# A change to a kernel

A Trainium2 kernel in raw Bass. Each change is traced through the code before it is run; then its result is given, and at the end why.

## The kernel

This version passes the check below. Parts that the changes do not touch are left out, as marked.

~~~python
import concourse.bass as bass
from concourse import mybir
from contextlib import ExitStack
def cross_attention_moe_kernel(
    nc: bass.Bass,
    x: bass.AP,
    ctx: bass.AP,
    ctx_t: bass.AP,
    mask: bass.AP,
    gate_t: bass.AP,
    w13: bass.AP,
    w2ab: bass.AP,
    w2c: bass.AP,
    out: bass.AP,
):
# ... lines 16 to 24 left out
    P = 128
    B, S, D = x.shape
    M = ctx.shape[1]
    E = gate_t.shape[2]
    UNITS = w13.shape[0]
    I = w13.shape[3] // 2
    KD = D // P
    SHARED = UNITS - E
    K = 6
    CAP = 128
    N = B * S
    SCALE = float(D) ** -0.5
    EPS = 1e-5
    BIG = 1e30
    HUGE = 3.0e38
    IC = [(0, P), (P, P), (2 * P, I - 2 * P)]
    RAW = 4
    JOBS = E + B
# ... lines 43 to 45 left out
    assert S == P and M == P and CAP == P and SHARED == 2 and E == 4 * B and JOBS % TURN == 0
    es = ExitStack()
    with es:
        def sb(name, shape, dt=F32):
            return es.enter_context(nc.sbuf_tensor(name, shape, dt))
        def bank(name):
            return es.enter_context(nc.psum_tensor(name, [P, 512], F32))
        def sem(name):
            return es.enter_context(nc.semaphore(name))
        tokens = nc.dram_tensor("tokens", [N + CAP, D], F32, kind="Internal").ap()
        total = nc.dram_tensor("total", [N + CAP, D], F32, kind="Internal").ap()
        table = nc.dram_tensor("slot_table", [CAP * E, 2], I32, kind="Internal").ap()
        def weights(tag):
            return (sb(f"w13h_{tag}", [P, KD * 2 * I], F32R), sb(f"w13l_{tag}", [P, KD * 2 * I], F32R),
                    sb(f"w2h_{tag}", [P, 3 * D], F32R), sb(f"w2l_{tag}", [P, 3 * D], F32R))
        ident = sb("ident", [P, P])
        before = sb("before", [P, P], BF16)
        ones = sb("ones", [P, P], BF16)
        valid = sb("valid", [P, B])
# ... lines 65 to 67 left out
        ids = sb("ids", [P, B], I32)
        raw13 = [sb(f"raw13_{r}", [P, KD * 2 * I]) for r in range(RAW)]
        raw2 = [sb(f"raw2_{r}", [P, 3 * D]) for r in range(RAW)]
        x_in = [sb(f"x_in{p}", [P, D]) for p in range(2)]
        c_in = [sb(f"c_in{p}", [P, D]) for p in range(2)]
        xe = [*x_in, *c_in, sb("xe4", [P, D])]
        tTh = sb("tTh", [P, D], F32R)
        tTl = sb("tTl", [P, D], F32R)
        act = sb("act", [P, I])
        h = sb("h", [P, I])
        hTh = sb("hTh", [P, 3 * P], F32R)
        hTl = sb("hTl", [P, 3 * P], F32R)
        y = [sb(f"y{p}", [P, D]) for p in range(2)]
        tabs = sb("tabs", [P, E, 2], I32)
        from5 = sb("from5", [P, RING], I32)
        to5 = sb("to5", [P, RING], I32)
        gate5 = sb("gate5", [P, RING])
        st1 = sb("st1", [P, 6])
# ... lines 86 to 91 stand in the diff
        rval = sb("rval", [P, 1])
        st2 = sb("st2", [P, 6])
        ag2 = sb("ag2", [P, 2])
        ve2 = sb("ve2", [P, 1])
        rs2 = sb("rs2", [P, 1])
        top8 = sb("top8", [P, 8])
        idx8 = sb("idx8", [P, 8], U32)
        ntop = sb("ntop", [P, 1])
        etop = sb("etop", [P, 8])
        elog = sb("elog", [P, E])
        esum = sb("esum", [P, 1])
        einv = sb("einv", [P, 1])
        posx = sb("posx", [P, E])
        taken = sb("taken", [P, E])
# ... lines 106 to 111 stand in the diff
            def sba(name, shape, dt=F32):
                return es_a.enter_context(nc.sbuf_tensor(name, shape, dt))
            maskf = sba("maskf", [P, B, M])
            maskb = sba("maskb", [P, B * M], U8)
            ct_in = [sba(f"ct_in{p}", [P, D]) for p in range(2)]
            x2n = [sba(f"x2n_{p}", [P, D]) for p in range(2)]
# ... lines 118 to 124 stand in the diff
            pT = sba("pT", [P, P])
            graw = sba("graw", [P, KD * E])
            gh = sba("gh", [P, KD * E], F32R)
            gl = sba("gl", [P, KD * E], F32R)
            dflt = sba("dflt", [P, E, 2], I32)
            oh = sba("oh", [P, K, E], BF16)
            ohp = sba("ohp", [P, K, E])
        w_even = weights("even")
        w_by = [w_even, w_odd]
        zeros = xe[4]
        UP = [[bank(f"up1_{p}"), bank(f"up3_{p}")] for p in range(2)]
        HT = bank("hT_ps")
        YB = bank("y_ps")
        TB = bank("tT_ps")
        AT = bank("attention_ps")
# ... lines 140 to 144 left out
        mask_ready = sem("mask_ready")
        gateh_ready = sem("gateh_ready")
        gatel_ready = sem("gatel_ready")
        x_ld = [sem(f"x_ld{p}") for p in range(2)]
        c_ld = [sem(f"c_ld{p}") for p in range(2)]
        raw13_in = [sem(f"raw13_in{r}") for r in range(RAW)]
        raw2_in = [sem(f"raw2_in{r}") for r in range(RAW)]
        wh13 = sem("wh13")
        wl13 = sem("wl13")
        wh2 = sem("wh2")
# ... lines 155 to 160 stand in the diff
        xnT_ready = sem("xnT_ready")
        scores_done = sem("scores_done")
        soft_link = sem("soft_link")
        soft_ready = sem("soft_ready")
        probs_ready = sem("probs_ready")
        pT_done = sem("pT_done")
        pT_ready = sem("pT_ready")
        read_done = sem("read_done")
        x2_ready = sem("x2_ready")
        ln2_link = sem("ln2_link")
# ... lines 171 to 182 left out
        pos_read = sem("pos_read")
        slot_link = sem("slot_link")
# ... lines 185 to 196 left out
        sum_ready = sem("sum_ready")
        tok_st = [sem(f"tok_st{p}") for p in range(2)]
        sum_st = [sem(f"sum_st{p}") for p in range(2)]
# ... lines 200 to 218 left out
        def even_odd(eng, first, pairs, step):
            with eng.Fori(0, pairs) as g:
                for j in range(2):
                    step(g * 2 + (first + j), (first + j) % 2, g + (first + j) // 2)
# ... lines 223 to 239 left out
                    self.chunk = g * 2 + i // 5
                    self.w = w_stay
        def by_turns(eng, step):
            for i in range(TURN):
                step(0, i)
            with eng.Fori(1, TURNS - 1) as g:
                for i in range(TURN):
                    step(g, i)
            for i in range(TURN):
# ... lines 249 to 254 stand in the diff
        def _(sp):
            def load_chunk(c, p):
                sp.dma_start(x_in[p][:, :], x[c]).then_inc(x_ld[p], 16)
                sp.dma_start(ct_in[p][:, :].rearrange("p (k m) -> p k m", k=KD), ctx_t[c]).then_inc(c_ld[p], 16)
                sp.dma_start(c_in[p][:, :], ctx[c]).then_inc(c_ld[p], 16)
            def load_unit13(w, r):
                sp.dma_start(raw13[r][:, :].rearrange("p (k i) -> p k i", k=KD), w13[w]).then_inc(raw13_in[r], 16)
            def load_unit2(w, r):
                sp.dma_start(raw2[r][:, 0:2 * D].rearrange("p (c n) -> p c n", c=2), w2ab[w]).then_inc(raw2_in[r], 16)
                sp.dma_start(raw2[r][0:IC[2][1], 2 * D:3 * D], w2c[w]).then_inc(raw2_in[r], 16)
            def reload_unit(w, r, use):
                r1, use1 = (r - 1) % RAW, use - (r == 0)
                sp.wait_ge(wl13, w * 2 - 6)
                sp.wait_ge(raw13_in[r1], use1 * 16 + 16)
                load_unit13(w, r)
                sp.wait_ge(wl2, w * 2 - 6)
                sp.wait_ge(raw2_in[r1], use1 * 32 + 32)
                load_unit2(w, r)
            def store_total(c, p):
# ... lines 274 to 285 stand in the diff
            load_chunk(1, 1)
            for w in range(RAW):
                load_unit13(w, w)
                load_unit2(w, w)
            step(0, 0, 0)
            step(1, 1, 0)
            reload_unit(4, 0, 1)
            step(2, 0, 1)
            reload_unit(5, 1, 1)
            even_odd(sp, 3, (B - 6) // 2, step)
# ... lines 296 to 301 stand in the diff
            with sp.Fori(0, (UNITS - 6) // RAW) as g:
                for j in range(RAW):
                    reload_unit(g * RAW + (6 + j), (6 + j) % RAW, g + (6 + j) // RAW)
            sp.wait_ge(added, 16 * JOBS)
            sp.dma_start(out.rearrange("b s d -> (b s) d"), total[0:N, :]).then_inc(out_st, 16)
            sp.wait_ge(out_st, 16)
        @block.gpsimd
        def _(pool):
            n = [0]
# ... lines 311 to 320 left out
            made(pool.iota(ids[:, :], pattern=[[P, B]], base=0, channel_multiplier=1))
# ... lines 322 to 324 left out
            made(pool.affine_select(out=before[:, :], in_=before[:, :], compare_op=ALU.is_gt, fill=0.0,
                                    base=0, pattern=[[1, P]], channel_multiplier=-1))
            made(pool.iota(dflt[:, :, 0], pattern=[[0, E]], base=N, channel_multiplier=1))
            pool.wait_ge(const_step, n[0])
            pool.sem_inc(const_ready, 1)
            pool.dma_start(table.rearrange("(p e) two -> p (e two)", p=P),
                           dflt[:, :, :].rearrange("p e two -> p (e two)")).then_inc(table_init, 16)
            pool.dma_start(tokens[N:N + CAP, :], zeros[:, :]).then_inc(rows_init, 16)
            pool.dma_start(total[N:N + CAP, :], zeros[:, :]).then_inc(rows_init, 16)
# ... lines 334 to 339 stand in the diff
                        out=table[:, :], out_offset=bass.IndirectOffsetOnAxis(ap=slot[p][:, k:k + 1], axis=0),
                        in_=vals[p][:, k, :], in_offset=None,
                        bounds_check=CAP * E - 1, oob_is_err=False).then_inc(table_st[p], 16)
            def slots_store(s, p):
                pool.wait_ge(vals_ready, s + 1)
                settled(pool)
# ... lines 346 to 356 stand in the diff
            step(B - 1, 1, B // 2 - 1, ahead=False)
            def rows_of(j, into, link):
                src = tabs[:, bass.ds(j.e, 1), 0] if j.expert else ids[:, bass.ds(j.chunk, 1)]
                pool.tensor_copy(into[:, j.q:j.q + 1], src).then_inc(link, 1)
            def gather(j):
                rows_of(j, from5, from_link)
                pool.wait_ge(from_link, j.n + 1)
                settled(pool)
                pool.indirect_dma_start(
                    out=xe[j.q][:, :], out_offset=None, in_=tokens[:, :],
                    in_offset=bass.IndirectOffsetOnAxis(ap=from5[:, j.q:j.q + 1], axis=0),
                    bounds_check=N + CAP - 1, oob_is_err=True).then_inc(xe_in[j.q], 16)
            def slots_of(j):
                rows_of(j, to5, gate_link)
                if j.expert:
                    ins = pool.tensor_copy(gate5[:, j.q:j.q + 1], tabs[:, bass.ds(j.e, 1), 1].bitcast(F32))
# ... lines 373 to 375 left out
            def scatter(j):
                pool.wait_ge(gate_link, j.n + 1)
                pool.wait_ge(by_ready, j.n + 1)
                settled(pool)
                pool.indirect_dma_start(
                    out=total[:, :], out_offset=bass.IndirectOffsetOnAxis(ap=to5[:, j.q:j.q + 1], axis=0),
                    in_=y[j.p][:, :], in_offset=None,
                    bounds_check=N + CAP - 1, oob_is_err=True, compute_op=ALU.add).then_inc(added, 16)
            pool.wait_ge(tok_st[0], 16)
            pool.wait_ge(x2_ready, B - 1)
            gather(Job(0, 0))
            slots_store(B - 1, 1)
            for p in range(2):
                pool.wait_ge(table_st[p], 16 * K * B // 2)
# ... lines 390 to 392 left out
            pool.wait_ge(x2_ready, B)
# ... lines 394 to 400 left out
            def job(g, i):
                j = Job(g, i)
                last_turn = isinstance(g, int) and g == TURNS - 1
                if not (last_turn and i + RING >= TURN):
                    pool.wait_ge(bxT_done, j.n + 1)
                    settled(pool)
                    gather(Job(g, i + RING))
                if after(j.n, 1):
                    if after(j.n, 2):
# ... lines 410 to 416 stand in the diff
            by_turns(pool, job)
            pool.wait_ge(added, 16 * (JOBS - 1))
            scatter(Job(TURNS - 1, TURN - 1))
            pool.wait_ge(added, 16 * JOBS)
        @block.scalar
        def _(ac):
            def split13(w, r, use, halves=(0, 1)):
                if 0 in halves:
                    ac.wait_ge(raw13_in[r], use * 16 + 16)
                n = KD * I
                for a in halves:
                    ac.activation(w[0][:, a * n:(a + 1) * n], raw13[r][:, a * n:(a + 1) * n],
                                  ACT.Copy).then_inc(wh13, 1)
            def split2(w, r, use):
                ac.wait_ge(raw2_in[r], use * 32 + 32)
                ac.activation(w[2][:, 0:2 * D], raw2[r][:, 0:2 * D], ACT.Copy).then_inc(wh2, 1)
                ac.activation(w[2][0:IC[2][1], 2 * D:3 * D], raw2[r][0:IC[2][1], 2 * D:3 * D],
                              ACT.Copy).then_inc(wh2, 1)
            def hi_of_hT(done, at, freed, free_at, ready):
# ... lines 436 to 438 left out
                ac.activation(hTh[:, 0:2 * P], HT[:, 0:2 * P], ACT.Copy)
                ac.activation(hTh[0:IC[2][1], 2 * P:3 * P], HT[0:IC[2][1], 2 * P:3 * P], ACT.Copy).then_inc(ready, 1)
            def tanh(s, p):
                ac.wait_ge(up_done, s + 1)
                if after(s, 1):
                    ac.wait_ge(gated_link, s)
                ac.activation(act[:, :], UP[p][0][:, 0:I], ACT.Tanh, scale=0.5).then_inc(tanh_ready, 1)
            def shared_hT(s):
                hi_of_hT(hT_done, s + 1, down_done, s if after(s, 1) else None, hTh_ready)
            def copy_xnT(c, first=False):
                ac.wait_ge(xnT_done, c + 1)
# ... lines 450 to 486 stand in the diff
            step(1, 1, 0)
            step(2, 0, 1)
            split13(w_stay, 1, 0)
            split2(w_stay, 1, 0)
            even_odd(ac, 3, (B - 4) // 2, step)
            step(B - 1, 1, B // 2 - 1, ahead=False)
            step(B, 0, B // 2, attend=False, ahead=False)
            def silu(j):
                ac.wait_ge(bup_done, j.n + 1)
                if after(j.n, 1):
                    ac.wait_ge(bh_ready, j.n)
                ac.activation(act[:, :], UP[j.p][0][:, 0:I], ACT.Silu).then_inc(bsilu_ready, 1)
            def hi_of_x(j):
                ac.wait_ge(bxT_done, j.n + 1)
                if after(j.n, 1):
                    ac.wait_ge(bup_done, j.n)
                ac.activation(tTh[:, :], TB[:, :], ACT.Copy).then_inc(bxTh_ready, 1)
            def weigh(j):
                ac.wait_ge(bdown_done, j.n + 1)
                ac.wait_ge(gates_ready, j.n + 1)
# ... lines 507 to 513 stand in the diff
                    if after(j.n, 3):
                        ac.wait_ge(bup_done, j.w_freed)
                    elif j.n == 2:
                        ac.wait_ge(up_done, B)
                    else:
                        ac.wait_ge(tT_done, B)
                        for p in range(2):
                            ac.wait_ge(tok_st[p], 16 * B // 2)
                split13(j.w, j.r, j.r_use, halves)
            def split2_of(j):
                if after(j.n, 3):
                    ac.wait_ge(bdown_done, j.w_freed)
                elif j.n == 2:
                    ac.wait_ge(down_done, B)
                else:
                    ac.wait_ge(sum_ready, B)
# ... lines 530 to 532 left out
            def job(g, i):
                j, prev, nxt = Job(g, i), Job(g, i - 1), Job(g, i + 1)
                first = isinstance(g, int) and j.n == 0
                last = isinstance(g, int) and j.n == JOBS - 1
                if not first:
                    hi_of_hT(bhT_done, j.n, bdown_done if after(j.n, 2) else down_done,
                             j.n - 1 if after(j.n, 2) else B, bhTh_ready)
                    if prev.expert:
                        split2_of(prev)
                if not last and nxt.expert:
                    split13_of(nxt, (0,))
                silu(j)
                if not last:
                    if not first:
# ... lines 547 to 549 left out
                    if first:
                        hi_of_x(nxt)
                if not first:
                    weigh(prev)
            hi_of_x(Job(0, 0))
            shared_hT(B - 1)
# ... lines 556 to 561 left out
        def _(ve):
            class Links:
                def __init__(self, s, n, step):
                    self.s, self.n, self.base, self.k = s, n, step * n, 0
                def done(self, ins):
                    ins.then_inc(self.s, 1)
                    self.k += 1
                    assert self.k <= self.n
                def wait(self):
                    ve.wait_ge(self.s, self.base + self.k)
            def split13(w, r, at, halves=(0, 1)):
                n = KD * I
                for a in halves:
                    ve.wait_ge(wh13, at + (a + 1))
                    ve.tensor_tensor(w[1][:, a * n:(a + 1) * n], raw13[r][:, a * n:(a + 1) * n],
                                     w[0][:, a * n:(a + 1) * n].bitcast(F32), ALU.subtract).then_inc(wl13, 1)
            def split2(w, r, at):
                parts = [(P, 0, 2 * D), (IC[2][1], 2 * D, 3 * D)]
                for a, (rows, lo, hi) in enumerate(parts):
                    ve.wait_ge(wh2, at + (a + 1))
                    ve.tensor_tensor(w[3][0:rows, lo:hi], raw2[r][0:rows, lo:hi],
                                     w[2][0:rows, lo:hi].bitcast(F32), ALU.subtract).then_inc(wl2, 1)
            def lo_of_hT(hi_ready, at, ready):
                ve.wait_ge(hi_ready, at)
                ve.tensor_tensor(hTl[:, 0:2 * P], HT[:, 0:2 * P], hTh[:, 0:2 * P].bitcast(F32), ALU.subtract)
                n = IC[2][1]
                ve.tensor_tensor(hTl[0:n, 2 * P:3 * P], HT[0:n, 2 * P:3 * P], hTh[0:n, 2 * P:3 * P].bitcast(F32),
                                 ALU.subtract).then_inc(ready, 1)
            def lo_of_x(hi_ready, at, ready):
                ve.wait_ge(hi_ready, at)
                ve.tensor_tensor(tTl[:, :], TB[:, :], tTh[:, :].bitcast(F32), ALU.subtract).then_inc(ready, 1)
            def norm_stats(c, src, st, ag, vv, link, ready):
                ln = Links(link, 2, c)
                ln.done(ve.bn_stats(st[:, :], src))
                ln.wait()
                settled(ve)
                ln.done(ve.bn_aggr(ag[:, :], st[:, :]))
                ln.wait()
                ve.tensor_scalar(vv[:, :], ag[:, 1:2], EPS, None, ALU.add).then_inc(ready, 1)
# ... lines 601 to 624 stand in the diff
                    ve.wait_ge(pos_read, s * 2)
                ve.scalar_tensor_tensor(posx[:, :], BE, float(E), taken[:, :], ALU.mult,
                                        ALU.add).then_inc(pos_read, 1)
                ve.wait_ge(pos_read, s * 2 + 1)
                ve.scalar_tensor_tensor(taken[:, :], ALL, float(E), taken[:, :], ALU.mult,
# ... lines 630 to 724 stand in the diff
            ve.tensor_reduce(valid[:, :], maskf[:, :, :], AX.X, ALU.max).then_inc(mask_ready, 1)
            ve.wait_ge(const_ready, 1)
            ve.tensor_copy(eio[:, :], eio_i[:, :]).then_inc(mask_ready, 1)
            ve.tensor_copy(taken[:, :], eio_i[:, :]).then_inc(mask_ready, 1)
# ... lines 729 to 744 stand in the diff
                    ve.wait_ge(bhT_done, j.n)
                else:
                    ve.wait_ge(hT_done, B)
                ve.tensor_tensor(h[:, :], act[:, :], UP[j.p][1][:, 0:I], ALU.mult).then_inc(bh_ready, 1)
            def job(g, i):
                j, prev, nxt = Job(g, i), Job(g, i - 1), Job(g, i + 1)
                first = isinstance(g, int) and j.n == 0
                last = isinstance(g, int) and j.n == JOBS - 1
                if not first:
                    lo_of_hT(bhTh_ready, j.n, bhTl_ready)
                    if prev.expert:
                        split2(prev.w, prev.r, (prev.e + 2) * 2)
# ... lines 757 to 763 stand in the diff
                        lo_of_x(bxTh_ready, j.n + 2, bxTl_ready)
                    if nxt.expert:
# ... lines 766 to 771 stand in the diff
            end = Job(TURNS - 1, TURN - 1)
            lo_of_hT(bhTh_ready, JOBS, bhTl_ready)
            split2(end.w, end.r, (end.e + 2) * 2)
        @block.tensor
        def _(pe):
            def transpose4(dst, src):
                for k in range(KD):
                    last = pe.transpose(dst[:, k * P:(k + 1) * P], src[:, k * P:(k + 1) * P], ident[:, :])
                return last
            def transpose_h():
                for j, (lo, n) in enumerate(IC):
                    last = pe.transpose(HT[0:n, j * P:(j + 1) * P], h[:, lo:lo + n], ident[:, :])
                return last
            def up(w, banks, first=0, last=KD):
                for k in range(first, last):
                    for a, b in ((tTh, w[0]), (tTh, w[1]), (tTl, w[0])):
                        for v in range(2):
                            o = (2 * k + v) * I
                            ins = pe.matmul(banks[v][:, 0:I], a[:, k * P:(k + 1) * P], b[:, o:o + I],
                                            start=(k == 0 and a is tTh and b is w[0]),
                                            stop=(k == KD - 1 and a is tTl))
                return ins
            def down(w):
                for j, (lo, n) in enumerate(IC):
                    for a, b in ((hTh, w[2]), (hTh, w[3]), (hTl, w[2])):
                        last = pe.matmul(YB[:, :], a[0:n, j * P:(j + 1) * P], b[0:n, j * D:(j + 1) * D],
                                         start=(j == 0 and a is hTh and b is w[2]),
                                         stop=(j == 2 and a is hTl))
                return last
            def count(dst, sel):
                for k in range(K):
                    last = pe.matmul(dst, sel[:, :], oh[:, k, :], start=(k == 0), stop=(k == K - 1))
                return last
            def shared_hT(s):
                pe.wait_ge(h_ready, s + 1)
                if after(s, 1):
                    pe.wait_ge(hTl_ready, s)
                transpose_h().then_inc(hT_done, 1)
            def shared_down(s):
                pe.wait_ge(hTl_ready, s + 1)
                if after(s, 1):
                    pe.wait_ge(sum_ready, s)
                else:
                    pe.wait_ge(wl2, 2)
                down(w_odd).then_inc(down_done, 1)
            def transpose_xn(c):
                pe.wait_ge(xn_ready, c + 1)
# ... lines 819 to 833 stand in the diff
                        for a, b in ((tTh, gh), (tTh, gl), (tTl, gh)):
# ... lines 835 to 842 stand in the diff
                if shared:
                    if after(s, 2):
                        pe.wait_ge(h_ready, s - 1)
                    elif s == 0:
                        pe.wait_ge(wl13, 1)
                    up(w_odd, UP[1 - p], 0, 1)
                if attend:
                    pe.wait_ge(pT_ready, c + 1)
                    pe.matmul(AT[:, :], pT[:, :], c_in[p][:, :], start=True, stop=True).then_inc(read_done, 1)
                if shared:
                    pe.wait_ge(oh_ready, s + 1)
# ... lines 854 to 862 stand in the diff
                    up(w_odd, UP[1 - p], 2, 3)
                if ahead:
# ... lines 865 to 877 stand in the diff
            step(2, 0, 1)
            even_odd(pe, 3, (B - 4) // 2, step)
            step(B - 1, 1, B // 2 - 1, ahead=False)
            step(B, 0, B // 2, attend=False, ahead=False)
            def transpose_x(j):
                pe.wait_ge(xe_in[j.q], j.q_use * 16 + 16)
                transpose4(TB, xe[j.q]).then_inc(bxT_done, 1)
            def job_up(j):
                pe.wait_ge(bxTl_ready, j.n + 1)
                if after(j.n, 2):
# ... lines 888 to 892 left out
                up(j.w, UP[j.p], 0, KD // 2)
                if j.expert:
                    pe.wait_ge(wl13, (j.e + 2) * 2 + 2)
                up(j.w, UP[j.p], KD // 2, KD).then_inc(bup_done, 1)
            def job_down(j):
# ... lines 898 to 900 left out
                if after(j.n, 1):
                    pe.wait_ge(by_ready, j.n)
                else:
                    pe.wait_ge(sum_ready, B)
# ... lines 905 to 908 left out
            def job(g, i):
                j, prev, nxt = Job(g, i), Job(g, i - 1), Job(g, i + 1)
                job_up(j)
                if isinstance(g, int) and j.n == 0:
                    shared_down(B - 1)
                    job_hT(j)
                    transpose_x(nxt)
                    return
                if not (isinstance(g, int) and j.n == JOBS - 1):
                    transpose_x(nxt)
                job_down(prev)
# ... lines 920 to 926 stand in the diff
            job_down(Job(TURNS - 1, TURN - 1))
def kernel(**inputs):
    import numpy as _np
    import concourse.bacc as _bacc
    from concourse import mybir as _mybir
    from concourse.bass_utils import run_bass_kernel_spmd as _run
    x = _np.ascontiguousarray(inputs["x"])
    ctx = _np.ascontiguousarray(inputs["ctx_2048"])
    mask = _np.ascontiguousarray(inputs["mask_BxS2_bk0"])
    gate_w, w1, w2, w3, sw1, sw2, sw3 = (
        _np.asarray(inputs["L0_ffn_" + n]) for n in ("gate_w", "w1", "w2", "w3", "sw1", "sw2", "sw3"))
    B, S, D = x.shape
    E, I, _ = w1.shape
    kd, n2 = D // 128, sw1.shape[0] // I
    a1 = _np.concatenate([sw1.reshape(n2, I, D), w1])
    a3 = _np.concatenate([sw3.reshape(n2, I, D), w3])
    a2 = _np.concatenate([sw2.reshape(D, n2, I).transpose(1, 0, 2), w2])
    w13 = _np.stack([a1, a3], axis=1).reshape(n2 + E, 2 * I, kd, 128).transpose(0, 3, 2, 1)
    a2 = a2.transpose(0, 2, 1)
    arrays = {
# ... lines 947 to 952 left out
        "w2ab": a2[:, 0:256].reshape(n2 + E, 2, 128, D).transpose(0, 2, 1, 3),
# ... lines 954 to 961 left out
    args.append(nc.dram_tensor("out_0", (B, S, D), _mybir.dt.float32, kind="ExternalOutput").ap())
# ... lines 963 to 965 left out
~~~

## The check

Each version is built for the chip and then run in the instruction-level simulator with its race detector on. The run must end, and the outputs must be finite and agree with the reference within bounds. A version can fail by a data race, a semaphore race, a deadlock, NaN or inf, wrong values, a read of memory that it has not written, or a refusal by the build. The simulator fills memory that was never written with NaN and refuses most reads of bytes that still belong to an earlier tile.

## Change 1, to the kernel above

~~~diff
--- before.py
+++ after.py
@@ -86,6 +86,7 @@
         ag1 = sb("ag1", [P, 2])
         ve1 = sb("ve1", [P, 1])
         rs1 = sb("rs1", [P, 1])
+        mr1 = sb("mr1", [P, 1])
         smin = sb("smin", [P, 1])
         rsum = sb("rsum", [P, 1])
         rinv = sb("rinv", [P, 1])
@@ -106,6 +107,7 @@
         slot = [sb(f"slot{p}", [P, K], I32) for p in range(2)]
         vals = [sb(f"vals{p}", [P, K, 2], I32) for p in range(2)]
         gated = sb("gated", [P, I])
+        x2_more = [sb(f"x2_{u}", [P, D]) for u in (2, 3)]
         w_stay = weights("stay")
         w_odd = weights("odd")
         with ExitStack() as es_a:
@@ -118,7 +120,7 @@
             xn = sba("xn", [P, D])
             xnT = sba("xnT", [P, D])
             maskn = sba("maskn", [P, M])
-            x2 = [sba(f"x2_{p}", [P, D]) for p in range(2)]
+            x2 = [sba(f"x2_{p}", [P, D]) for p in range(2)] + x2_more
             sm = sba("sm", [P, M])
             sn = sba("sn", [P, M])
             pr = sba("pr", [P, M])
@@ -155,6 +157,7 @@
         wl2 = sem("wl2")
         ln1_link = sem("ln1_link")
         var1_ready = sem("var1_ready")
+        pow_link = sem("pow_link")
         rstd1_ready = sem("rstd1_ready")
         xn_ready = sem("xn_ready")
         xnT_done = sem("xnT_done")
@@ -249,6 +252,10 @@
                 step(TURNS - 1, i)
         def after(n, least):
             return not isinstance(n, int) or n >= least
+        def by_four(eng, first, fours, step):
+            with eng.Fori(0, fours) as g:
+                for j in range(4):
+                    step(g * 4 + (first + j), (first + j) % 2, g * 2 + (first + j) // 2, (first + j) % 4)
         def settled(eng):
             eng.nop(nofuse=True)
         @block.sync
@@ -274,12 +281,15 @@
                 sp.wait_ge(sum_ready, c + 1)
                 sp.dma_start(total[bass.ds(c * P, P), :], y[p][:, :]).then_inc(sum_st[p], 16)
             def step(c, p, half, load=True):
-                if after(c, 2):
-                    store_total(c - 2, p)
+                if after(c, 3):
+                    store_total(c - 3, 1 - p)
+                if load:
+                    sp.wait_ge(x2_ready, c + 1)
+                    load_chunk(c + 2, p)
                 sp.wait_ge(x2n_ready, c + 1)
                 sp.dma_start(tokens[bass.ds(c * P, P), :], x2n[p][:, :]).then_inc(tok_st[p], 16)
-                if load:
-                    load_chunk(c + 2, p)
+            for p in range(2):
+                sp.sem_inc(sum_st[p], 16)
             load_chunk(0, 0)
             sp.dma_start(maskb[:, :], mask.rearrange("b m -> (b m)").partition_broadcast(P)).then_inc(mask_in, 16)
             sp.dma_start(graw[:, :].rearrange("p (k e) -> p k e", k=KD), gate_t).then_inc(gate_in, 16)
@@ -296,6 +306,7 @@
             step(B - 3, 1, B // 2 - 2)
             step(B - 2, 0, B // 2 - 1, load=False)
             step(B - 1, 1, B // 2 - 1, load=False)
+            store_total(B - 3, 1)
             store_total(B - 2, 0)
             store_total(B - 1, 1)
             assert (UNITS - 6) % RAW == 0
@@ -334,6 +345,11 @@
             def rstd(c, var_ready, ve, rs, ready):
                 pool.wait_ge(var_ready, c + 1)
                 pool.tensor_tensor(rs[:, :], ve[:, :], mhalf[:, :], ALU.pow).then_inc(ready, 1)
+            def rstd1(c):
+                rstd(c, var1_ready, ve1, rs1, pow_link)
+                pool.wait_ge(pow_link, c + 1)
+                pool.scalar_tensor_tensor(mr1[:, :], ag1[:, 0:1], -1.0, rs1[:, :], ALU.mult,
+                                          ALU.mult).then_inc(rstd1_ready, 1)
             def slots(p):
                 for k in range(K):
                     pool.indirect_dma_start(
@@ -346,11 +362,11 @@
                 slots(p)
             def step(c, p, half, shared=True, ahead=True):
                 if ahead:
-                    rstd(c + 1, var1_ready, ve1, rs1, rstd1_ready)
+                    rstd1(c + 1)
                 rstd(c, var2_ready, ve2, rs2, rstd2_ready)
                 if shared:
                     slots_store(c - 1, 1 - p)
-            rstd(0, var1_ready, ve1, rs1, rstd1_ready)
+            rstd1(0)
             pool.wait_ge(table_init, 16)
             step(0, 0, 0, shared=False)
             even_odd(pool, 1, (B - 2) // 2, step)
@@ -410,7 +426,7 @@
                         pool.wait_ge(added, (j.n - 1) * 16)
                     else:
                         for p in range(2):
-                            pool.wait_ge(sum_st[p], 16 * B // 2)
+                            pool.wait_ge(sum_st[p], 16 * B // 2 + 16)
                     scatter(Job(g, i - 1))
                 if not (last_turn and i + 2 >= TURN):
                     slots_of(Job(g, i + 2))
@@ -450,37 +466,48 @@
                 if not first:
                     ac.wait_ge(scores_done, c)
                 ac.activation(xnT[:, :], AT[:, :], ACT.Copy).then_inc(xnT_ready, 1)
+            def norm1_apply(c, p):
+                ac.wait_ge(rstd1_ready, c + 1)
+                if after(c, 1):
+                    ac.wait_ge(xnT_done, c)
+                ac.activation(xn[:, :], x_in[p][:, :], ACT.Identity, bias=mr1[:, 0:1],
+                              scale=rs1[:, 0:1]).then_inc(xn_ready, 1)
+            def probs(c):
+                ac.wait_ge(soft_ready, c + 1)
+                if after(c, 1):
+                    ac.wait_ge(pT_done, c)
+                ac.activation(pr[:, :], sn[:, :], ACT.Exp, bias=smin[:, :], scale=-1.0,
+                              accum_out=rsum[:, :]).then_inc(probs_ready, 1)
             def step(c, p, half, attend=True, shared=True, ahead=True):
                 s = c - 1
                 if after(s, 1):
                     shared_hT(s - 1)
                 if attend:
-                    ac.wait_ge(soft_ready, c + 1)
+                    ac.wait_ge(pT_done, c + 1)
                     if after(c, 1):
-                        ac.wait_ge(pT_done, c)
-                    ac.activation(pr[:, :], sn[:, :], ACT.Exp, bias=smin[:, :], scale=-1.0,
-                                  accum_out=rsum[:, :]).then_inc(probs_ready, 1)
+                        ac.wait_ge(read_done, c)
+                    ac.activation(pT[:, :], AT[:, M:2 * M], ACT.Copy).then_inc(pT_ready, 1)
                 if shared:
                     ac.wait_ge(top_ready, s + 1)
                     if after(s, 1):
                         ac.wait_ge(vals_ready, s)
                     ac.activation(elog[:, :], LG, ACT.Exp, bias=ntop[:, :], accum_out=esum[:, :])
                     ac.activation(etop[:, :], top8[:, :], ACT.Exp, bias=ntop[:, :]).then_inc(etop_ready, 1)
-                if attend:
-                    ac.wait_ge(pT_done, c + 1)
-                    if after(c, 1):
-                        ac.wait_ge(read_done, c)
-                    ac.activation(pT[:, :], AT[:, M:2 * M], ACT.Copy).then_inc(pT_ready, 1)
                 if ahead:
+                    norm1_apply(c + 1, 1 - p)
                     copy_xnT(c + 1)
                 if shared:
                     tanh(s, 1 - p)
                 if attend:
                     ac.wait_ge(tT_done, c + 1)
                     ac.activation(tTh[:, :], TB[:, :], ACT.Copy).then_inc(tTh_ready, 1)
+                if ahead:
+                    probs(c + 1)
+            norm1_apply(0, 0)
             copy_xnT(0, first=True)
             ac.wait_ge(gate_in, 16)
             ac.activation(gh[:, :], graw[:, :], ACT.Copy).then_inc(gateh_ready, 1)
+            probs(0)
             step(0, 0, 0, shared=False)
             split13(w_odd, 0, 0)
             split2(w_odd, 0, 0)
@@ -507,7 +534,7 @@
                 if after(j.n, 2):
                     ac.wait_ge(added, (j.n - 1) * 16)
                 else:
-                    ac.wait_ge(sum_st[j.p], 16 * B // 2)
+                    ac.wait_ge(sum_st[j.p], 16 * B // 2 + 16)
                 ac.activation(y[j.p][:, :], YB[:, :], ACT.Copy, scale=gate5[:, j.q:j.q + 1]).then_inc(by_ready, 1)
             def split13_of(j, halves):
                 if 0 in halves:
@@ -601,24 +628,41 @@
             def norm1_stats(c, p, half):
                 ve.wait_ge(x_ld[p], half * 16 + 16)
                 norm_stats(c, x_in[p][:, :], st1, ag1, ve1, ln1_link, var1_ready)
-            def norm1_apply(c, p, first=False):
-                ve.wait_ge(rstd1_ready, c + 1)
-                if not first:
-                    ve.wait_ge(xnT_done, c)
-                ve.tensor_scalar(xn[:, :], x_in[p][:, :], ag1[:, 0:1], rs1[:, 0:1], ALU.subtract,
-                                 ALU.mult).then_inc(xn_ready, 1)
-            def route_top(s):
+            def route_top(s, c, attend):
                 ve.wait_ge(logits_done, s + 1)
                 settled(ve)
                 ln = Links(top_link, 2, s)
                 ln.done(ve.max(top8[:, :], LG))
+                if attend:
+                    softmax_inv(c)
                 ln.wait()
                 settled(ve)
                 ln.done(ve.max_index(idx8[:, :], top8[:, :], LG))
                 ve.tensor_scalar(ntop[:, :], top8[:, 0:1], -1.0, None, ALU.mult).then_inc(top_ready, 1)
+                if attend:
+                    softmax_valid(c)
                 ln.wait()
                 ve.tensor_tensor(oh[:, :, :], idx8[:, 0:K].unsqueeze(2).to_broadcast([P, K, E]),
                                  eio[:, :].unsqueeze(1).to_broadcast([P, K, E]), ALU.is_equal).then_inc(oh_ready, 1)
+            def softmax_inv(c):
+                ve.wait_ge(probs_ready, c + 1)
+                ve.reciprocal(rinv[:, :], rsum[:, :]).then_inc(ln2_link, 1)
+            def softmax_valid(c):
+                ve.wait_ge(ln2_link, c * 4 + 1)
+                ve.tensor_scalar(rval[:, :], rinv[:, :], valid[:, bass.ds(c, 1)], None,
+                                 ALU.mult).then_inc(ln2_link, 1)
+            def mask_negated(c):
+                ve.tensor_scalar(maskn[:, :], maskf[:, bass.ds(c, 1), :].squeeze(1), -BIG, BIG, ALU.mult, ALU.add)
+            def mask_scores(c):
+                ve.wait_ge(scores_done, c + 1)
+                ve.scalar_tensor_tensor(sm[:, :], AT[:, 0:M], -SCALE, maskf[:, bass.ds(c, 1), :].squeeze(1),
+                                        ALU.mult, ALU.mult).then_inc(soft_link, 1)
+            def max_score(c):
+                ve.wait_ge(soft_link, c + 1)
+                settled(ve)
+                ve.tensor_tensor_reduce(out=sn[:, :], in0=sm[:, :], in1=maskn[:, :],
+                                        scale=1.0, scalar=HUGE, op0=ALU.add, op1=ALU.min,
+                                        accum_out=smin[:, :]).then_inc(soft_ready, 1)
             def route_counts(s):
                 ve.wait_ge(pos_done, s + 1)
                 if after(s, 1):
@@ -630,95 +674,96 @@
                                         ALU.add).then_inc(pos_read, 1)
                 ve.wait_ge(etop_ready, s + 1)
                 ve.reciprocal(einv[:, :], esum[:, :]).then_inc(slot_link, 1)
-            def route_picks(s, p, half):
+            def route_ids(s, p, half):
                 if after(s, 2):
                     ve.wait_ge(table_st[p], half * (16 * K))
+                ve.tensor_copy(vals[p][:, :, 0], ids[:, bass.ds(s, 1)].to_broadcast([P, K]))
+            def route_gates(s, p):
+                ve.wait_ge(slot_link, s * 2 + 1)
+                ve.tensor_scalar(vals[p][:, :, 1].bitcast(F32), etop[:, 0:K], einv[:, 0:1], None, ALU.mult)
+            def route_picks(s):
+                ve.wait_ge(pos_read, s * 2 + 2)
                 ve.tensor_tensor(ohp[:, :, :], oh[:, :, :], posx[:, :].unsqueeze(1).to_broadcast([P, K, E]),
                                  ALU.mult).then_inc(slot_link, 1)
-                ve.tensor_copy(vals[p][:, :, 0], ids[:, bass.ds(s, 1)].to_broadcast([P, K]))
             def route_slots(s, p):
                 ve.wait_ge(slot_link, s * 2 + 2)
-                ve.tensor_scalar(vals[p][:, :, 1].bitcast(F32), etop[:, 0:K], einv[:, 0:1], None, ALU.mult)
                 with nc.allow_low_precision(reason="whole numbers under 2 ** 24, one of each row's nonzero"):
                     ve.tensor_reduce(slot[p][:, :], ohp[:, :, :], AX.X, ALU.add).then_inc(vals_ready, 1)
-            def shared_gate(s, p):
+            def gate_begin(s, p):
                 ve.wait_ge(tanh_ready, s + 1)
                 ve.scalar_tensor_tensor(gated[:, :], act[:, :], 1.0, UP[p][0][:, 0:I], ALU.add,
                                         ALU.mult).then_inc(gated_link, 1)
+            def gate_end(s, p):
                 if after(s, 1):
                     ve.wait_ge(hT_done, s)
                 ve.wait_ge(gated_link, s + 1)
                 ve.scalar_tensor_tensor(h[:, :], gated[:, :], 0.5, UP[p][1][:, 0:I], ALU.mult,
                                         ALU.mult).then_inc(h_ready, 1)
-            def store_sum(s, p, half):
+            def store_sum(s, p, half, u):
                 ve.wait_ge(down_done, s + 1)
-                if after(s, 2):
-                    ve.wait_ge(sum_st[p], half * 16)
-                ve.tensor_tensor(y[p][:, :], YB[:, :], x2[p][:, :], ALU.add).then_inc(sum_ready, 1)
-            def step(c, p, half, attend=True, shared=True, ahead=True):
+                ve.wait_ge(sum_st[p], half * 16 + 16)
+                ve.tensor_tensor(y[p][:, :], YB[:, :], x2[u][:, :], ALU.add).then_inc(sum_ready, 1)
+            def step(c, p, half, u, attend=True, shared=True, ahead=True):
                 s, ps = c - 1, 1 - p
                 halfs = half - 1 + p
-                if attend:
-                    ve.tensor_scalar(maskn[:, :], maskf[:, bass.ds(c, 1), :].squeeze(1), -BIG, BIG, ALU.mult, ALU.add)
-                    ve.wait_ge(scores_done, c + 1)
-                    ve.scalar_tensor_tensor(sm[:, :], AT[:, 0:M], -SCALE, maskf[:, bass.ds(c, 1), :].squeeze(1),
-                                            ALU.mult, ALU.mult).then_inc(soft_link, 1)
-                    ve.wait_ge(soft_link, c + 1)
-                    settled(ve)
-                    ve.tensor_tensor_reduce(out=sn[:, :], in0=sm[:, :], in1=maskn[:, :],
-                                            scale=1.0, scalar=HUGE, op0=ALU.add, op1=ALU.min,
-                                            accum_out=smin[:, :]).then_inc(soft_ready, 1)
-                if shared:
-                    route_top(s)
+                if after(s, 2):
+                    store_sum(s - 2, ps, halfs - 1, (u + 1) % 4)
                 if after(s, 1):
                     lo_of_hT(hTh_ready, s, hTl_ready)
-                if attend:
-                    ve.wait_ge(probs_ready, c + 1)
-                    ve.reciprocal(rinv[:, :], rsum[:, :]).then_inc(ln2_link, 1)
+                if shared:
+                    route_top(s, c, attend)
+                else:
+                    softmax_inv(c)
+                    softmax_valid(c)
                 if ahead:
                     norm1_stats(c + 1, 1 - p, half + p)
                 if attend:
-                    ve.wait_ge(ln2_link, c * 4 + 1)
-                    ve.tensor_scalar(rval[:, :], rinv[:, :], valid[:, bass.ds(c, 1)], None,
-                                     ALU.mult).then_inc(ln2_link, 1)
-                if after(s, 1):
-                    store_sum(s - 1, p, half - 1)
-                if ahead:
-                    norm1_apply(c + 1, 1 - p)
-                if attend:
                     ve.wait_ge(read_done, c + 1)
                     ve.wait_ge(ln2_link, c * 4 + 2)
-                    if after(c, 2):
-                        ve.wait_ge(sum_ready, c - 1)
-                    ve.scalar_tensor_tensor(x2[p][:, :], AT[:, :], rval[:, :], x_in[p][:, :], ALU.mult,
+                    if after(c, 3):
+                        ve.wait_ge(sum_ready, c - 2)
+                    ve.scalar_tensor_tensor(x2[u][:, :], AT[:, :], rval[:, :], x_in[p][:, :], ALU.mult,
                                             ALU.add).then_inc(x2_ready, 1)
                 if shared:
                     route_counts(s)
                 if attend:
                     ve.wait_ge(x2_ready, c + 1)
-                    ve.bn_stats(st2[:, :], x2[p][:, :]).then_inc(ln2_link, 1)
-                if shared:
-                    route_picks(s, ps, halfs)
+                    ve.bn_stats(st2[:, :], x2[u][:, :]).then_inc(ln2_link, 1)
+                if shared:
+                    route_ids(s, ps, halfs)
                 if attend:
                     ve.wait_ge(ln2_link, c * 4 + 3)
                     settled(ve)
                     ve.bn_aggr(ag2[:, :], st2[:, :]).then_inc(ln2_link, 1)
+                    if shared:
+                        route_gates(s, ps)
                     ve.wait_ge(ln2_link, c * 4 + 4)
                     ve.tensor_scalar(ve2[:, :], ag2[:, 1:2], EPS, None, ALU.add).then_inc(var2_ready, 1)
-                if shared:
-                    route_slots(s, ps)
+                elif shared:
+                    route_gates(s, ps)
+                if shared:
+                    route_picks(s)
                 if attend:
                     ve.wait_ge(rstd2_ready, c + 1)
                     if after(c, 2):
                         ve.wait_ge(tok_st[p], half * 16)
-                    ve.tensor_scalar(x2n[p][:, :], x2[p][:, :], ag2[:, 0:1], rs2[:, 0:1], ALU.subtract,
+                    ve.tensor_scalar(x2n[p][:, :], x2[u][:, :], ag2[:, 0:1], rs2[:, 0:1], ALU.subtract,
                                      ALU.mult).then_inc(x2n_ready, 1)
                 if shared:
-                    shared_gate(s, ps)
+                    route_slots(s, ps)
+                if ahead:
+                    mask_negated(c + 1)
+                if shared:
+                    gate_begin(s, ps)
+                if ahead:
+                    mask_scores(c + 1)
+                if shared:
+                    gate_end(s, ps)
+                if ahead:
+                    max_score(c + 1)
                 if attend:
                     lo_of_x(tTh_ready, c + 1, tTl_ready)
             norm1_stats(0, 0, 0)
-            norm1_apply(0, 0, first=True)
             ve.wait_ge(mask_in, 16)
             ve.tensor_copy(maskf[:, :, :].rearrange("p b m -> p (b m)"), maskb[:, :]).then_inc(mask_ready, 1)
             ve.wait_ge(mask_ready, 1)
@@ -729,16 +774,20 @@
             ve.wait_ge(mask_ready, 4)
             ve.wait_ge(gateh_ready, 1)
             ve.tensor_tensor(gl[:, :], graw[:, :], gh[:, :].bitcast(F32), ALU.subtract).then_inc(gatel_ready, 1)
-            step(0, 0, 0, shared=False)
+            mask_negated(0)
+            mask_scores(0)
+            max_score(0)
+            step(0, 0, 0, 0, shared=False)
             split13(w_odd, 0, 0)
             split2(w_odd, 0, 0)
-            step(1, 1, 0)
-            step(2, 0, 1)
+            step(1, 1, 0, 1)
+            step(2, 0, 1, 2)
             split13(w_stay, 1, 2)
             split2(w_stay, 1, 2)
-            even_odd(ve, 3, (B - 4) // 2, step)
-            step(B - 1, 1, B // 2 - 1, ahead=False)
-            step(B, 0, B // 2, attend=False, ahead=False)
+            assert B % 4 == 0
+            by_four(ve, 3, B // 4 - 1, step)
+            step(B - 1, 1, B // 2 - 1, 3, ahead=False)
+            step(B, 0, B // 2, 0, attend=False, ahead=False)
             def gate(j):
                 ve.wait_ge(bsilu_ready, j.n + 1)
                 if after(j.n, 1):
@@ -757,7 +806,7 @@
                 if not last and nxt.expert:
                     split13(nxt.w, nxt.r, (nxt.e + 2) * 2, halves=(0,))
                 if first:
-                    store_sum(B - 1, 1, B // 2 - 1)
+                    store_sum(B - 1, 1, B // 2 - 1, 3)
                 gate(j)
                 if not last:
                     if not first:
@@ -766,6 +815,7 @@
                         split13(nxt.w, nxt.r, (nxt.e + 2) * 2, halves=(1,))
                     if first:
                         lo_of_x(bxTh_ready, j.n + 2, bxTl_ready)
+            store_sum(B - 2, 0, B // 2 - 1, 2)
             lo_of_x(bxTh_ready, 1, bxTl_ready)
             lo_of_hT(hTh_ready, B, hTl_ready)
             by_turns(ve, job)
@@ -819,15 +869,15 @@
                 if not (isinstance(c, int) and c == 0):
                     pe.wait_ge(x2_ready, c)
                 transpose4(AT, xn).then_inc(xnT_done, 1)
+            def scores(c, p, half):
+                pe.wait_ge(xnT_ready, c + 1)
+                pe.wait_ge(c_ld[p], half * 32 + 32)
+                for k in range(KD):
+                    last = pe.matmul(AT[:, 0:M], xnT[:, k * P:(k + 1) * P], ct_in[p][:, k * M:(k + 1) * M],
+                                     start=(k == 0), stop=(k == KD - 1))
+                last.then_inc(scores_done, 1)
             def step(c, p, half, attend=True, shared=True, ahead=True):
                 s = c - 1
-                if attend:
-                    pe.wait_ge(xnT_ready, c + 1)
-                    pe.wait_ge(c_ld[p], half * 32 + 32)
-                    for k in range(KD):
-                        last = pe.matmul(AT[:, 0:M], xnT[:, k * P:(k + 1) * P], ct_in[p][:, k * M:(k + 1) * M],
-                                         start=(k == 0), stop=(k == KD - 1))
-                    last.then_inc(scores_done, 1)
                 if shared:
                     pe.wait_ge(tTl_ready, s + 1)
                     for k in range(KD):
@@ -835,8 +885,6 @@
                             last = pe.matmul(LG, a[:, k * P:(k + 1) * P], b[:, k * E:(k + 1) * E],
                                              start=(k == 0 and a is tTh and b is gh), stop=(k == KD - 1 and a is tTl))
                     last.then_inc(logits_done, 1)
-                if after(s, 1):
-                    shared_hT(s - 1)
                 if attend:
                     pe.wait_ge(probs_ready, c + 1)
                     pe.transpose(AT[:, M:2 * M], pr[:, :], ident[:, :]).then_inc(pT_done, 1)
@@ -854,9 +902,6 @@
                     pe.wait_ge(etop_ready, s + 1)
                     count(BE, before)
                     count(ALL, ones).then_inc(pos_done, 1)
-                if after(s, 1):
-                    shared_down(s - 1)
-                if shared:
                     up(w_odd, UP[1 - p], 1, 2)
                     if not after(s, 1):
                         pe.wait_ge(wl13, 2)
@@ -865,13 +910,20 @@
                     transpose_xn(c + 1)
                 if shared:
                     up(w_odd, UP[1 - p], 3, 4).then_inc(up_done, 1)
+                if ahead:
+                    scores(c + 1, 1 - p, half + p)
                 if attend:
                     pe.wait_ge(x2n_ready, c + 1)
                     if shared:
                         pe.wait_ge(pos_read, s * 2 + 2)
                     transpose4(TB, x2n[p]).then_inc(tT_done, 1)
+                if after(s, 1):
+                    shared_down(s - 1)
+                if shared:
+                    shared_hT(s)
             pe.wait_ge(const_ready, 1)
             transpose_xn(0)
+            scores(0, 0, 0)
             step(0, 0, 0, shared=False)
             pe.wait_ge(gatel_ready, 1)
             step(1, 1, 0)
@@ -920,7 +972,6 @@
                 job_hT(j)
             pe.wait_ge(pos_read, 2 * B)
             transpose_x(Job(0, 0))
-            shared_hT(B - 1)
             pe.wait_ge(wl13, 4)
             pe.wait_ge(wl2, 4)
             by_turns(pe, job)
~~~

### Trace

1. The hunks in order.
 - SBUF: `mr1` and two extra `x2` tiles outside `es_a`; `x2` becomes four tiles, of which 0 and 1 stay in `es_a`.
 - New semaphore `pow_link`; helper `by_four`.
 - SP: totals stored three steps late, chunk loads gated by `x2_ready`, and `sem_inc(sum_st[p], 16)` at the start.
 - Pool: `rstd1` adds a product into `mr1`; `sum_st` thresholds rise by 16.
 - ACT: takes over `norm1_apply`; `probs(c + 1)` runs at the end of step c.
 - DVE: reordered; softmax front half of c+1 runs in step c; `store_sum(s - 2)` opens the step.
 - PE: `scores(c + 1)` moves into step c; `shared_down(s - 1)` and `shared_hT(s)` close it.

2. Sizes. YB takes D columns of a 512-column bank and `transpose4` fills KD blocks, so D=512 and KD=4 fit. B=8, E=32 agrees with `B % 4 == 0`, `E == 4 * B` and (34-6)%4=0, and is used below. The extra space is 4 KiB plus a few bytes; I is not printed, so no total can be formed.

3. `by_four(ve, 3, 1, step)`: j=0..3 gives c=3,4,5,6, p=1,0,1,0, half=1,2,2,3, u=3,0,1,2. Then step 7 has u=3 and step 8 u=0. All equal c%2, c//2 and c%4.

4. `store_sum(s - 2, ps, halfs - 1, (u + 1) % 4)`. At c=3: chunk 0, y[1-1=0], halfs-1=0, tile 0. At c=6: chunk 3, y[1], half 3-1+0-1=1, tile 3. At c=8: chunk 5, y[1], half 2, tile 1. Then chunk 6 uses tile 2 with half 3, and chunk 7 tile 3 with half 3. Indices hold.

5. Does the raised `sum_st` count agree? Each starts at 16. Chunk 0 waits 16 and chunk 2 waits 32, met by the increment plus store 0. Chunk 6 waits 64 = 16 + stores 0, 2, 4. The end value is 80 = 16*8//2+16, the threshold in `weigh` and in the pool. Store 0 follows `sum_ready` 1, which follows the wait for 16, so no DMA part-count can meet that first wait. The Trainium skill's DMA page says a DMA semaphore must be 0 at first DMA use; here it is 16. Every wait is still a multiple of 16 and the total is exact, yet whether a build check enforces that rule is not visible. It stays a residual risk.

6. SP: stores 0..4 occur in steps 3..7, then B-3, B-2, B-1. Step 7 waits `sum_ready` 5, given by DVE at the head of step 7. The load of c+2 into `x_in[p]`, `ct_in[p]`, `c_in[p]` waits `x2_ready` c+1. Is ACT finished with `x_in[p]`? x2(c) waits `read_done`, behind scores(c), `xnT_ready`, `xnT_done` and `xn_ready`. Yes, and `read_done` covers the other two buffers.

7. `ag1` and `ve1` have pool readers. DVE overwrites them in `norm1_stats(c + 1)`, after `softmax_inv(c)` waited `probs_ready` c+1. That lies behind scores(c), xn(c) and `rstd1_ready` c+1, which is the increment of the `mr1` instruction. The same chain protects `rs1` and `mr1` from being rewritten under ACT. The read of `rs1` into `mr1` waits `pow_link` c+1. All operands are SBUF, so the pool may touch them. ACT computes x·rs1 + (−mean·rs1), the same value up to rounding.

8. AT bank. `transpose_xn(c + 1)` waits `x2_ready` c+1; scores(c+1) waits `xnT_ready` c+2, so ACT has left the bank. DVE's `mask_scores(c + 1)` reads after `scores_done` c+2. The next PE write, the transpose of `pr`, waits `probs_ready`, which is behind `soft_ready` and thus behind that read. The read matmul waits `pT_ready`. Ordered by bank throughout.

9. Softmax buffers. `sn` and `smin` are rewritten by `max_score(c + 1)` after DVE waited for probs(c). `rsum` is rewritten by probs(c+1) after `soft_ready` c+2, later on DVE's in-order queue than the reciprocal. `pr` waits `pT_done`, `pT` waits `read_done`. `maskn` precedes the `soft_link` increment on the strict-FIFO DVE, and `max_score` waits that count.

10. `ln2_link` per chunk: reciprocal 1, rval 2, bn_stats 3, bn_aggr 4; waits c*4+1 to +4 match, including step 0 through the `else`. `top_link` keeps two per step with `softmax_inv` between. `slot_link`: `einv` +1, picks +2; gates wait +1, `route_slots` +2. Gates and ids precede the reduce that increments `vals_ready` on DVE.

11. TB. The definitions of `LG`, `BE` and `ALL` are left out. The wait on `pos_read` before `transpose4(TB, ...)` survives, as does that on `tTl_ready` before logits. ACT's read of LG follows `top_ready`, raised after `max_index`; counts wait `oh_ready` and `etop_ready`. These orders hold wherever the regions lie among TB's columns.

12. HT and YB. PE step c: `shared_down(s - 1)` waits `hTl_ready` s and `sum_ready` s-1, both raised at the head of DVE step c. `shared_hT(s)` then waits `h_ready` s+1 and `hTl_ready` s, so both readers of HT are gone. ACT's `shared_hT(s - 1)` waits `hT_done` s, raised at the end of PE step c-1, and `down_done` s-1, raised in the same step. UP banks: `h_ready` s-1 still guards the reuse.

13. Is there a cycle? Middle step c=4. DVE: store_sum(1) needs down(1), done in PE step 3; lo_of_hT needs ACT's head. Softmax needs probs(4), from ACT's tail of step 3. Stats(5), pool, ACT norm(5), PE `transpose_xn(5)` after x2(4), ACT copy and scores(5) follow. PE's up(3,4) gives tanh(3), `gate_begin`, `mask_scores(5)`, `gate_end`, `max_score(5)`. TB transpose needs x2n(4), issued earlier on DVE; then ACT tTh, probs(5), DVE lo_of_x. No edge goes back. Step 0: pre-loop `max_score(0)` feeds `probs(0)`, after `gateh_ready` was raised, so `gatel_ready` does not block.

14. Is `x2` protected across four tiles? x2(c) waits `sum_ready` c-2 while tile u was read by store_sum(c-4). At c=3 the count 1 is reached at the head of the same step. Good.

15. Does `w_even` overwrite tile 1 of `x2`, still read by store_sum(5) in DVE step 8? ACT's first job split follows `shared_hT(B - 1)`, which waits `hT_done` 8, behind `h_ready` 8 at the end of DVE's step 8. Tiles 2 and 3, read later still, lie outside `es_a`. That also covers `oh` and `ohp`.

16. Tail. PE step 8 does down(6) and hT(7); the removed `shared_hT(B - 1)` is thus issued once. DVE's store_sum(6) gives `sum_ready` 7 for `shared_down(B - 1)`; store_sum(7) comes in job 0. `gather(Job(0, 0))` writes `x_in[0]` after `x2_ready` 7, the last use of chunk 6.

17. Forecast: a pass. The riskiest new access is the pool's read of `ag1` against DVE's next `bn_aggr`, closed by `ve.wait_ge(probs_ready, c + 1)` before `norm1_stats`. What remains open is the pre-incremented DMA semaphore, the pool's `scalar_tensor_tensor` as an accepted form, and unprinted space.

Verdict before the run: it passes the check (chance of passing: 84 in 100).

### Result

The version was refused by the build.

~~~text
ValueError: I-353: Engine Pool is invalid for TensorScalarPtr instruction. Must be DVE. A scalar_tensor_tensor runs only on the Vector engine (DVE), and the compiler refuses the program. Use nc.vector.scalar_tensor_tensor
  line 1014, in kernel: cross_attention_moe_kernel(nc, *args)
  line 319, in cross_attention_moe_kernel: @block.gpsimd
  line 369, in _: rstd1(0)
  line 351, in rstd1: pool.scalar_tensor_tensor(mr1[:, :], ag1[:, 0:1], -1.0, rs1[:, :], ALU.mult,
~~~

## Trying a fix

The build stopped at `rstd1(0)`: the new `pool.scalar_tensor_tensor` into `mr1` becomes a TensorScalarPtr instruction, which the message says is invalid on Pool and must run on DVE. Trace step 17 left that form open, so this is not a step that found the fault. The Pool has to hand ACT the product of minus the mean and `rs1`, and only an accepted instruction may form it. Pool's `tensor_tensor` is accepted: `rstd` already uses it on one-column tiles. It lacks the factor -1.0, so DVE can write the negated mean into `mr1` before the `ve1` instruction that raises `var1_ready`, and the Pool can multiply `mr1` by `rs1` in place. Moving the whole product to DVE would make DVE wait for the Pool's power again, which the change removed. No other printed Pool call uses `scalar_tensor_tensor`.

~~~diff
--- before.py
+++ after.py
@@ -349,6 +349,5 @@
                 rstd(c, var1_ready, ve1, rs1, pow_link)
                 pool.wait_ge(pow_link, c + 1)
-                pool.scalar_tensor_tensor(mr1[:, :], ag1[:, 0:1], -1.0, rs1[:, :], ALU.mult,
-                                          ALU.mult).then_inc(rstd1_ready, 1)
+                pool.tensor_tensor(mr1[:, :], mr1[:, :], rs1[:, :], ALU.mult).then_inc(rstd1_ready, 1)
             def slots(p):
                 for k in range(K):
@@ -625,4 +624,5 @@
                 ln.done(ve.bn_aggr(ag[:, :], st[:, :]))
                 ln.wait()
+                ve.tensor_scalar(mr1[:, :], ag[:, 0:1], -1.0, None, ALU.mult)
                 ve.tensor_scalar(vv[:, :], ag[:, 1:2], EPS, None, ALU.add).then_inc(ready, 1)
             def norm1_stats(c, p, half):
~~~

The Pool now issues only `tensor_tensor` here, the form `rstd` already builds with. `var1_ready` rises on a later DVE instruction than the write of `mr1`, so the Pool reads it finished. DVE rewrites `mr1` for c+1 only after `probs_ready` c+1, which lies behind `rstd1_ready` c+1 and ACT's `xn`. No count or tile size changes. Still unproven are the pre-incremented `sum_st`, the SBUF total and the reordered steps, which the refusal hid; these weigh more than the patch. Chance of passing: 77 in 100.

The patched version passed the check.

The run confirms that the build accepts `tensor_tensor` on Pool for `mr1`, and that the reordered steps behind the refusal pass the check; nothing ran on a chip. The patch cures the fault for the check. It gives up only the sign flip on Pool: DVE issues one more instruction per chunk, and ACT keeps `norm1_apply`. The two hunks were run together, so neither is proven alone.

## Why change 1 failed

The message supplies the rule that decides the case: a `scalar_tensor_tensor` is accepted only on DVE. The message names only the engine and the instruction, and no semaphore value, shape or memory space; every operand of the call is in SBUF.

Before the change nothing printed broke that rule. `scalar_tensor_tensor` was printed only with `ve`, and the pool's printed compute calls were `iota`, `affine_select`, `tensor_copy` and `tensor_tensor`.

On a chip. The build refuses this version, so no program exists and nothing reaches a chip.

The trace in hindsight. Step 7 went wrong. It closed the new Pool instruction with "All operands are SBUF, so the pool may touch them". That checks the memory the engine can reach, not whether the engine has the instruction. Step 17 then left "the pool's `scalar_tensor_tensor` as an accepted form" open and still forecast a pass.

The printed code gave a warning: the call is the only printed `scalar_tensor_tensor` on `pool`, and the others are on `ve`. That is a hint and no proof, since the rule itself is printed nowhere before the message.

Step 5 treated the start value of 16 on `sum_st` as a residual risk. The patched version keeps that `sem_inc` and passes, so the check does not refuse it. The Trainium skill's DMA page says that a DMA semaphore must be 0 at first DMA use, and the simulator's pass does not settle that for a chip.

Step 17 is right that the wait on `probs_ready` orders the pool's read of `ag1` before the next `bn_aggr`. In the patched version the pool no longer reads `ag1`, and the same wait orders its use of `mr1` before the next DVE write. The deciding risk was the instruction, not the access.

To carry over. When a change puts a compute instruction on Pool, check that the engine accepts that very instruction, apart from whether its operands are in SBUF: `scalar_tensor_tensor` is DVE only, while a `tensor_tensor` multiply of two `[P, 1]` tiles was accepted on Pool here.
